# Rebalancing the first graph layer between gathered and projected chunks: block counts, buffer depths, pick placement, slot prefetch on the tensor engine, and scratch sharing in the setup phase

A Trainium2 kernel in raw Bass, reviewed for correctness before it was run.

## The reference

~~~python
import numpy as np
import jax
import jax.numpy as jnp
def _softmax(x, axis=-1):
    return jax.nn.softmax(x, axis=axis)
def _gelu(x):
    return jax.nn.gelu(x, approximate=True)
def _silu(x):
    return jax.nn.silu(x)
def _sigmoid(x):
    return jax.nn.sigmoid(x)
def _layernorm(x, axis=-1, eps=1e-05):
    m = jnp.mean(x, axis=axis, keepdims=True)
    v = jnp.var(x, axis=axis, keepdims=True)
    return (x - m) / jnp.sqrt(v + eps)
def _scatter_add(tgt, idx, src, axis=0):
    return tgt.at[idx].add(src)
def _segment_sum(src, seg, n):
    return jax.ops.segment_sum(src, seg, n)
kernel_name = 'mk_gnn_resnorm_d2_gnn_r8_336cfc'
def setup_inputs(seed: int=0):
    np.random.seed(seed)
    _w = jnp.asarray
    def _rec_inputs():
        import jax
        import jax.numpy as jnp
        _gk = jax.random.key(seed)
        x = -0.000202 + 1 * jax.random.normal(jax.random.fold_in(_gk, 1), (12500, 64), jnp.float32)
        src = jax.random.randint(jax.random.fold_in(_gk, 2), (400000,), 0, 12500, jnp.int32)
        dst = jnp.minimum((12500 * jax.random.uniform(jax.random.fold_in(_gk, 3), (400000,)) ** 2.0).astype(jnp.int32), 99999)
        _o = jnp.argsort(dst, stable=True)
        src = src[_o]
        dst = dst[_o]
        edge_attr_64 = -2.25437e-05 + 0.999858 * jax.random.normal(jax.random.fold_in(_gk, 12), (400000, 64), jnp.float32)
        edge_type_32 = jax.random.randint(jax.random.fold_in(_gk, 13), (400000,), 0, 32, jnp.int32)
        return (x, src, dst, edge_attr_64, edge_type_32)
    x, src, dst, edge_attr_64, edge_type_32 = _rec_inputs()
    def _L0_gnn_setup():
        import jax, jax.numpy as jnp
        import numpy as np
        NEG_SLOPE = 0.01
        N, E, D, R = (12500, 125000, 64, 32)
        key = jax.random.key(seed)
        ks = jax.random.split(key, 8)
        return {'nfeat': jax.random.normal(ks[0], (N, D), dtype=jnp.float32), 'efeat': jax.random.normal(ks[1], (E, D), dtype=jnp.float32), 'src': jax.random.randint(ks[2], (E,), 0, N, dtype=jnp.int32), 'dst': jax.random.randint(ks[3], (E,), 0, N, dtype=jnp.int32), 'etype': jax.random.randint(ks[4], (E,), 0, R, dtype=jnp.int32), 'relation_weight': jax.random.normal(ks[5], (R, D, D), dtype=jnp.float32) * 0.05, 'res_w1': jax.random.normal(ks[6], (D, D), dtype=jnp.float32) * 0.05, 'res_w2': jax.random.normal(ks[7], (D, D), dtype=jnp.float32) * 0.05}
    _L0_gnn_all = _L0_gnn_setup()
    _L0_gnn_in = {k: v for k, v in _L0_gnn_all.items() if k in ('relation_weight', 'res_w1', 'res_w2')}
    del _L0_gnn_all
    def _L1_gnn_setup():
        import jax, jax.numpy as jnp
        import numpy as np
        key = jax.random.key(seed)
        k1, k2, k3 = jax.random.split(key, 3)
        N_SRC, N_DST, E, D = (12500, 12500, 200000, 64)
        h = jax.random.normal(k1, (N_SRC, D), dtype=jnp.float32)
        src_idx = jax.random.randint(k2, (E,), 0, N_SRC, dtype=jnp.int32)
        dst_idx = jax.random.randint(k3, (E,), 0, N_DST, dtype=jnp.int32)
        return {'h': h, 'src_idx': src_idx, 'dst_idx': dst_idx, 'num_src': N_SRC, 'num_dst': N_DST}
    _L1_gnn_all = _L1_gnn_setup()
    _L1_gnn_in = {k: v for k, v in _L1_gnn_all.items() if k in ()}
    del _L1_gnn_all
    return {'x': x, 'src': src, 'dst': dst, 'edge_attr_64': edge_attr_64, 'edge_type_32': edge_type_32, 'L0_gnn_relation_weight': _L0_gnn_in['relation_weight'], 'L0_gnn_res_w1': _L0_gnn_in['res_w1'], 'L0_gnn_res_w2': _L0_gnn_in['res_w2']}
def reference(x, src, dst, edge_attr_64, edge_type_32, L0_gnn_relation_weight, L0_gnn_res_w1, L0_gnn_res_w2):
    import jax
    import jax.numpy as jnp
    def _L0_gnn_ref(nfeat, efeat, src, dst, etype, relation_weight, res_w1, res_w2):
        import jax, jax.numpy as jnp
        import numpy as np
        NEG_SLOPE = 0.01
        N, D = nfeat.shape
        h = nfeat
        h_proj = jnp.einsum('nd,rde->rne', h, relation_weight)
        t_r = h_proj[etype, src]
        h_r = h_proj[etype, dst]
        att = jnp.sum(t_r * jnp.tanh(h_r + efeat), axis=-1)
        seg_max = jax.lax.stop_gradient(jax.ops.segment_max(att, dst, num_segments=N))
        att_exp = jnp.exp(att - seg_max[dst])
        denom = jax.ops.segment_sum(att_exp, dst, num_segments=N)
        a = att_exp / denom[dst]
        msg = h[src] * a[:, None]
        h_nb = jax.ops.segment_sum(msg, dst, num_segments=N)
        out = jax.nn.leaky_relu((h + h_nb) @ res_w1.T, NEG_SLOPE) + jax.nn.leaky_relu(h * h_nb @ res_w2.T, NEG_SLOPE)
        return out
    def _L1_gnn_ref(h, src_idx, dst_idx, num_src, num_dst):
        import jax, jax.numpy as jnp
        import numpy as np
        ones = jnp.ones(src_idx.shape[0], dtype=h.dtype)
        out_deg = jnp.clip(jax.ops.segment_sum(ones, src_idx, num_segments=num_src), 1.0)
        in_deg = jnp.clip(jax.ops.segment_sum(ones, dst_idx, num_segments=num_dst), 1.0)
        norm_src = out_deg ** (-1.0)
        norm_dst = in_deg ** (-1.0)
        feat_src = h * norm_src[:, None]
        msgs = feat_src[src_idx]
        rst = jax.ops.segment_sum(msgs, dst_idx, num_segments=num_dst)
        return rst * norm_dst[:, None]
    x = _layernorm(x + _L0_gnn_ref(x, edge_attr_64, src, dst, edge_type_32, L0_gnn_relation_weight, L0_gnn_res_w1, L0_gnn_res_w2), axis=-1)
    x = _layernorm(x + _L1_gnn_ref(x, src, dst, 12500, 12500), axis=-1)
    return x
_drawn_inputs = setup_inputs
def setup_inputs(seed=0):
    import zlib
    import numpy as np
    out = dict(_drawn_inputs(seed))
    spreads = {}
    factors = {}
    for name, (base, spread) in spreads.items():
        noise = np.random.default_rng([zlib.crc32(name.encode()), seed]).standard_normal(out[name].shape)
        drawn = base * np.exp(spread * noise) if base else spread * noise
        out[name] = jnp.asarray(drawn.astype(out[name].dtype))
    for name, factor in factors.items():
        out[name] = (out[name] * factor).astype(out[name].dtype)
    return out
~~~

## The kernel before

This version passed the check below.

Parts that the change does not touch are left out, as marked.

~~~python
import concourse.bass as bass
from concourse import mybir
from contextlib import ExitStack
F32 = mybir.dt.float32
BF16 = mybir.dt.bfloat16
I32 = mybir.dt.int32
U8 = mybir.dt.uint8
ALU = mybir.AluOpType
ACT = mybir.ActivationFunctionType
AX = mybir.AxisListType
P = 128
N, E, D, R = 12500, 400000, 64, 32
T = E // P
G = 25
CHUNKS = T // G
PAIRS = CHUNKS // 2
NB = -(-N // P)
NPAD = NB * P
TAILROWS = N - (NB - 1) * P
GB = 7
GROUPS = NB // GB
PB = 2 * GB
W = D + 1
RW = D + 2
BIG = 1.0e30
EPS = 1.0e-5
SLOPE = 0.01
PAIR_ROWS = R // 2
VECS = 3
KEYS = 4 * R
MT = 5 * G
FAR = 55
TPP = (CHUNKS - FAR) // 5
TILES = P * TPP
WINDOWS = NPAD // 4
STEPS = TILES - 1 + N // 4
K = 15
PER = 6
BLOCKS = PER * FAR
UC = -(-(BLOCKS * K + 1) // P)
KSLOTS, WSLOTS = 4, 3
MADE = "made by the program itself, in these bounds"
assert T * P == E and NB * P >= N and G * CHUNKS == T and GB * GROUPS == NB and GROUPS % 2 == 0
assert KEYS == P and BLOCKS * K >= STEPS and FAR % 5 == 0 and FAR % 2 == 1 and PER % 2 == 0 and PER % WSLOTS == 0
def later(count):
    return not (isinstance(count, int) and count == 0)
def in_rows(v, rows, n):
    flat = v if len(v.shape) == 2 else v.rearrange("p w t -> p (w t)")
    return flat[:, 0:rows * (1 + n)].rearrange("p (w t) -> p w t", t=1 + n)
class Steps:
    def __init__(self, engine, sem):
# ... lines 52 to 68 left out
def wide_of(v, n=D):
    return v.unsqueeze(2).to_broadcast([P, v.shape[1], n])
def attention_nodes(nc, sb, ps, sem, res_w1, res_w2, x, xs, ident, iota_row, pool_past, node_end, valid, key, tail,
                    count_s, sums0, ytab):
    with ExitStack() as c:
        DEEP = 4
# ... lines 75 to 94 left out
        BANK = 512
# ... lines 96 to 102 left out
        def by_group(v, n):
            return v.rearrange("p (s b) d -> p s b d", s=n)
        def wide_by_group(v, n, width):
            return v.rearrange("p (s b) -> p s b", s=n).unsqueeze(3).to_broadcast([P, n, GB, width])
        def in_banks(v, n, width):
            return v[:, 0:n, 0:GB * width].rearrange("p s (b d) -> p s b d", d=width)
        rows_in = [sem(c, f"rows_in{s}") for s in range(DEEP)]
        y_out = [sem(c, f"y_out{s}") for s in range(2)]
# ... lines 111 to 124 left out
        ALL = len(turns)
# ... lines 126 to 128 left out
        with nc.Block() as block:
# ... lines 130 to 154 left out
            def _(dve):
                link = Steps(dve, vstep)
                SETUP = 2
# ... lines 158 to 346 left out
def mean_nodes(nc, sb, ps, sem, xs, iota_row, pool_past, node_end, valid, key, tail, count_d, sums1, out):
    with ExitStack() as c:
# ... lines 349 to 365 left out
        with nc.Block() as block:
            @block.sync
            def _(sp):
# ... lines 369 to 377 left out
                n0 = (GROUPS - 1) * GB * P
                sp.dma_start(out[n0:n0 + (GB - 1) * P, :].rearrange("(b j) d -> j b d", j=P), y[:, 1, 0:GB - 1, :]).then_inc(y_out[1], 16)
                sp.dma_start(out[(NB - 1) * P:N, :], y[0:TAILROWS, 1, GB - 1, :]).then_inc(y_out[1], 16)
                sp.wait_ge(y_out[0], 16 * (GROUPS // 2))
# ... lines 382 to 386 left out
            def _(dve):
                link = Steps(dve, vstep)
                SETUP, PER_PAIR = 2, 2 * 8
                def stage(g, s):
                    nc.vector.tensor_copy(idx[:, s, :], node_end[:, bass.ds(g * GB, GB)]).then_inc(staged, 1)
                nc.vector.memset(eps[:, :], EPS).then_inc(eps_ready, 1)
                link.then(nc.vector.tensor_copy(shifted[:, :], key[:, :]))
# ... lines 394 to 456 left out
def gnn_program(nc, x, src, dst, edge_attr, etype, rel_w, res_w1, res_w2, out):
    ctx = ExitStack()
    with ctx:
        def sb(c, name, shape, dt=F32):
            return c.enter_context(nc.sbuf_tensor(name, shape, dt))
        def ps(c, name, shape):
            return c.enter_context(nc.psum_tensor(name, shape, F32))
        def sem(c, name):
            return c.enter_context(nc.semaphore(name))
        table = nc.dram_tensor("table", ((NPAD + 4 * 3) * PAIR_ROWS, VECS * D), F32).ap()
        sums0 = nc.dram_tensor("sums0", (E, RW), F32).ap()
        sums1 = nc.dram_tensor("sums1", (E, D), F32).ap()
        ytab = nc.dram_tensor("ytab", (NPAD, D), F32).ap()
        table_vec = table.rearrange("a (b d) -> (a b) d", b=VECS)
        tile_keys = nc.dram_tensor("tile_keys", (TILES, MT), F32).ap()
        step_keys = nc.dram_tensor("step_keys", (UC * P, MT), U8).ap()
        cum_list = nc.dram_tensor("cum_list", (16 + UC * P,), I32).ap()
        pe_list = nc.dram_tensor("pe_list", (BLOCKS * 16,), U8).ap()
        sp_list = nc.dram_tensor("sp_list", (BLOCKS * 2,), I32).ap()
        proj_d = nc.dram_tensor("proj_d", (P, TILES + 16, D), F32).ap()
# ... lines 477 to 517 left out
        with ExitStack() as c1:
            SLOTS = 4
            POOL_DUP, ACT_DUP = 6, 3
            DVE_DUP = PAIR_ROWS - POOL_DUP - ACT_DUP
            FIRST = 4
            C0 = FAR * G
            xs = sb(c1, "x_by_part", [P, NB, D])
            w_all = sb(c1, "w_all", [P, 2, 8, D])
# ... lines 526 to 529 left out
            QUART = R * D // 4
# ... lines 531 to 535 left out
            LAST, CUT = N - (P - 1) * NB, P - 16
# ... lines 537 to 547 left out
            BLANK = 12 * PAIR_ROWS * VECS * D // P
            LP, LB = BLOCKS // 5, 5
            TILE_OF = T // MT
            SEARCH = 14
            NK = TPP * MT
# ... lines 553 to 570 left out
            base = sb(c1, "base", [P, UC])
            kk = sb(c1, "kk", [P, UC, MT])
            kk8 = sb(c1, "kk8", [P, UC, MT], U8)
            cum_at = sb(c1, "cum_at", [LP, 3, LB, K], I32)
            block_no = sb(c1, "block_no", [LP, LB])
            pe_rows = sb(c1, "pe_rows", [LP, LB, 16], U8)
            sp_rows = sb(c1, "sp_rows", [LP, LB, 2], I32)
            first_low = sb(c1, "first_low", [P, TILE_OF], I32)
            first_high = sb(c1, "first_high", [P, TILE_OF], I32)
            node_low = kk[:, :, :].rearrange("p u e -> p (u e)")[:, 0:TILE_OF * P // 2].bitcast(BF16).rearrange("p (k j) -> p k j", j=P)
            node_high = sb(c1, "node_high", [P, TILE_OF, NB], BF16)
            ps_n = ps(c1, "ps_n", [P, 3, NB])
            node_marks = sb(c1, "node_marks", [P, NB])
            all_n = sb(c1, "all_n", [P, NB])
            node_cum = sb(c1, "node_cum", [P, NB])
            last_tile = sb(c1, "last_tile", [P, NB])
            last_i = sb(c1, "last_i", [P, NB], I32)
# ... lines 588 to 602 left out
            def opening(engine, step, reads_x=True):
# ... lines 604 to 607 left out
                if reads_x:
                    engine.wait_ge(x_in, 48)
            def part(engine, step, n0, n1):
                with engine.Fori(n0, n1) as i:
                    for s in range(SLOTS):
                        step(SLOTS * i + s, s, i)
# ... lines 614 to 616 left out
            END = NB // SLOTS
            with nc.Block() as block:
                @block.sync
                def _(sp):
# ... lines 621 to 632 left out
                    def store(b, s, i):
                        sp.wait_ge(dup_ready, b + 1)
                        for k in range(4):
                            sp.wait_ge(taken[k], b + 1)
                        sp.dma_start(table_by_part[:, bass.ds(b, 1), :],
                                     rows[:, s:s + 1, :, :].rearrange("p o r c -> p o (r c)")).then_inc(stored[s], 16)
                    opening(sp, store, False)
                    sp.dma_start(src_sb[:, 0:T], src_v).then_inc(idx_in, 16)
                    with nc.allow_non_contiguous_dma(reason="one number of each partition"):
# ... lines 642 to 663 left out
                    sp.wait_ge(lists_out, 32)
                    sp.dma_start(pe_tab[:, :], pe_list.unsqueeze(0)).then_inc(lists_in, 16)
                    sp.dma_start(sp_tab[:, :], sp_list.unsqueeze(0)).then_inc(lists_in, 16)
                    part(sp, store, 20, END)
# ... lines 668 to 676 left out
                def _(pool):
# ... lines 678 to 681 left out
                    def duplicate(b, s, i):
                        if later(b):
                            pool.wait_ge(xbT_ready, b)
                        pool.sem_inc(pool_past, 1)
                        pool.tensor_copy(xb[:, :, :], xs[:, bass.ds(b, 1), :].to_broadcast([P, 2, D])).then_inc(xb_ready, 1)
                        if later(i):
                            pool.wait_ge(stored[s], 16 * i)
                        pool.sem_inc(pool_past, 1)
                        pool.tensor_copy(rows[:, s, PAIR_ROWS - POOL_DUP:PAIR_ROWS, D:2 * D],
                                         xs[:, bass.ds(b, 1), :].to_broadcast([P, POOL_DUP, D])).then_inc(dup_ready, 1)
                    opening(pool, duplicate)
                    pool.iota(tile_no[:, :], [[1, TPP]], base=1, channel_multiplier=TPP,
# ... lines 694 to 779 left out
                def _(dve):
# ... lines 781 to 823 left out
                    link.then(nc.vector.tensor_scalar(first_high[:, :], firsts, 7, None, ALU.logical_shift_right))
                    nc.vector.tensor_tensor(node_low[:, :, :], iota_row[:, 0:P].unsqueeze(1).to_broadcast([P, TILE_OF, P]),
                                            first_low[:, :].unsqueeze(2).to_broadcast([P, TILE_OF, P]), ALU.is_equal)
                    nc.vector.tensor_tensor(node_high[:, :, :], iota_row[:, 0:NB].unsqueeze(1).to_broadcast([P, TILE_OF, NB]),
                                            first_high[:, :].unsqueeze(2).to_broadcast([P, TILE_OF, NB]), ALU.is_equal).then_inc(hots_ready, 1)
                    part(dve, quarters, 6, 8)
                    dve.wait_ge(marks_mm, 1)
# ... lines 831 to 859 left out
                    dve.wait_ge(kk_in, 16 * UC)
                    link.then(nc.vector.tensor_tensor(kk[:, :, :], kk[:, :, :], base[:, :].unsqueeze(2).to_broadcast([P, UC, MT]), ALU.subtract))
                    nc.vector.tensor_scalar(kk8[:, :, :], kk[:, :, :], 0.0, float(KEYS + 1), ALU.max, ALU.min).then_inc(kk_ready, 1)
                    def search(q):
                        at = slice(q * SEARCH, (q + 1) * SEARCH)
                        dve.wait_ge(iota_done, 6)
                        dve.wait_ge(dst_in[q % 2], 16 * SEARCH * (q // 2 + 1))
                        link.then(nc.vector.tensor_tensor(upto_node[:, :, :], found_dst[:, q % 2, :, :],
                                                          node_no[:, at].unsqueeze(2).to_broadcast([P, SEARCH, MT]), ALU.is_le))
                        nc.vector.tensor_reduce(in_tile[:, at], upto_node[:, :, :], AX.X, ALU.add).then_inc(searched, 1)
                    search(0)
                    for q, (n0, n1) in enumerate(((17, 18), (18, 19), (19, 20), (20, 22), (22, 23)), 1):
                        part(dve, quarters, n0, n1)
                        search(q)
                    part(dve, quarters, 23, END)
                    closing(quarters)
                    search(6)
                    dve.wait_ge(searched, 7)
# ... lines 878 to 885 left out
                def _(act):
# ... lines 887 to 891 left out
                    def quarters(b, s, i):
                        if not (isinstance(b, int) and b == NB - 1):
                            take_x(b + 1, (s + 1) % 2, (s + 1) % SLOTS)
                        take_out(act, nc.scalar.copy, 1, b, s, i)
                        nc.scalar.copy(rows[:, s, DVE_DUP:DVE_DUP + ACT_DUP, D:2 * D],
                                       xs[:, bass.ds(b, 1), :].to_broadcast([P, ACT_DUP, D]))
                        take_out(act, nc.scalar.copy, 3, b, s, i)
                    take_x(0, 0, 0)
# ... lines 900 to 902 left out
        with ExitStack() as c2:
# ... lines 904 to 912 left out
            WH = (W + 1) // 2
            BANK = 512
# ... lines 915 to 964 left out
            EARLY = 16
            LAST = ((0, EARLY), (EARLY, G))
# ... lines 967 to 971 left out
            with nc.Block() as block:
                @block.sync
                def _(sp):
                    def load(c, s):
                        sp.dma_start(ef[:, s, :, :], edges[:, bass.ds(c * G, G), :]).then_inc(ef_in[s], 16)
                    def inputs(b, k):
                        g0 = nc.values_load(sp_tab[0:1, bass.ds(2 * b, 1)], engines=[mybir.EngineType.SP],
                                            min_val=0, max_val=N // 4 - 1, skip_runtime_bounds_check_because=MADE)
                        if not isinstance(b, int) or b >= WSLOTS:
                            sp.wait_ge(found_mm, b - WSLOTS + 1)
                            sp.sem_inc(sp_past, 1)
                        for h in range(2):
                            sp.dma_start(win[64 * h:64 * h + 64, k, :, :],
                                         windows[:, bass.ds(g0, K), 2 * h * D:(2 * h + 1) * D]).then_inc(win_in[k], 16)
                    def keys(b, slot):
                        sp.dma_start(keyb[:, slot, :],
                                     step_list[bass.ds((b * K + 1) * MT, K * MT)].unsqueeze(0).to_broadcast([P, K * MT])).then_inc(key_in[slot], 16)
                    def outputs(b, k):
                        i0 = nc.values_load(sp_tab[0:1, bass.ds(2 * b + 1, 1)], engines=[mybir.EngineType.SP],
# ... lines 991 to 996 left out
                        sp.dma_start(proj_d[:, bass.ds(i0, K + 1), :],
                                     found[:, k, :].rearrange("p (i d) -> p i d", d=D)).then_inc(found_out, 16)
                    def far(c, s):
                        for j in range(PER):
                            b = PER * c + j
# ... lines 1002 to 1012 left out
                    def projected(c, s, k, c5):
                        sp.wait_ge(slot_ready, c + 1)
                        sp.sem_inc(sp_past, 1)
                        sp.dma_start(gd[:, s, :, :], proj_v[:, bass.ds(k, 1), G * c5:G * c5 + G, :].rearrange("p o e d -> p (o e) d")).then_inc(pd_in[s], 16)
                    load(0, 0)
                    load(1, 1)
# ... lines 1019 to 1027 left out
                    for k in range(KSLOTS):
                        sp.wait_ge(key_in[k], 16 * len(range(k, BLOCKS + 2, KSLOTS)))
                    def near(n, m):
                        c, s = FAR + 10 * n + m, (m + 1) % 2
# ... lines 1032 to 1036 left out
                    for m in range(10):
                        near(0, m)
                    with sp.Fori(1, (CHUNKS - FAR) // 10) as n:
                        for m in range(10):
                            near(n, m)
                @block.gpsimd
                def _(pool):
                    def gather(c, s, both, early=G):
                        pool.wait_ge(slot_ready, c + 1)
                        pool.sem_inc(pool_past, 1)
                        for g in range(G):
# ... lines 1048 to 1050 left out
                            if both:
                                pool.indirect_dma_start(
                                    out=gd[:, s, g, :], out_offset=None, in_=table_vec,
                                    in_offset=bass.IndirectOffsetOnAxis(ap=idx_d[:, s, g:g + 1], axis=0)).then_inc(gd_in[s], 16)
                    with pool.Fori(0, FAR // 2) as i:
                        gather(2 * i, 0, True)
                        gather(2 * i + 1, 1, True)
                    gather(FAR - 1, 0, True)
                    gather(FAR, 1, False)
                    with pool.Fori(FAR // 2 + 1, PAIRS) as i:
                        gather(2 * i, 0, False)
                        gather(2 * i + 1, 1, False)
                    gather(CHUNKS - 1, 0, False, early=EARLY)
                @block.vector
                def _(dve):
                    link_far, link_near, plan = Steps(dve, vstep), Steps(dve, vstep_near), Steps(dve, pstep)
                    SETUP, FAR_STEPS, NEAR_STEPS = 4, 12, 11
# ... lines 1068 to 1074 left out
                    def low_hots(c, link):
                        if later(c):
                            dve.wait_ge(onehot_ready, c)
                        at = bass.ds(c * G, G)
                        nc.vector.tensor_scalar(digit[:, 0, :], src_sb[:, at], P - 1, None, ALU.bitwise_and)
                        link.then(nc.vector.tensor_scalar(digit[:, 1, :], src_sb[:, at], 7, None, ALU.logical_shift_right))
# ... lines 1081 to 1090 left out
                    assert link_far.n == SETUP
                    def picks(c, s, i, j):
                        b, k, at = PER * c + j, j % WSLOTS, PER * s + j
                        dve.wait_ge(key_in[at % KSLOTS], 16 * (2 * PER // KSLOTS * i + at // KSLOTS + 1))
                        if j >= WSLOTS or later(c):
                            dve.wait_ge(found_mm, b - WSLOTS + 1)
                        nc.vector.tensor_tensor(pick[:, k, :], keyb[:, at % KSLOTS, :], lane_ps.to_broadcast([P, K * MT]),
                                                ALU.is_equal).then_inc(pick_ready, 1)
                    def front(c, s, i, link, far=False):
                        if far:
                            picks(c, s, i, 0)
                        at = bass.ds(c * G, G)
                        at_d = bass.ds(c * G + 1, G)
                        nc.vector.tensor_copy(side, odd[:, s, :])
                        link.then(nc.vector.tensor_tensor(same[:, :], dst_sb[:, at_d], dst_sb[:, at], ALU.is_equal))
                        link.then(nc.vector.tensor_scalar(gap[:, :], same[:, :], -1.0, BIG, ALU.add, ALU.mult))
                        if far:
                            picks(c, s, i, 1)
                    def back(c, s, i, link, far=False, t0=0, t1=G, before=G):
                        n, k = t1 - t0, c + (1 if t0 else 0)
                        arg_t, att_t = gd[:, s, t0:t1, :] if far else arg_ps[:, t0:t1, :], att[:, t0:t1]
                        add_t, run_t = in_rows(add, W, n), in_rows(run, W, n)
                        if far:
                            dve.wait_ge(ef_in[s], 16 * (i + 1))
                            dve.wait_ge(gd_in[s], 16 * G * (i + 1))
                            nc.vector.tensor_tensor(arg_t, arg_t, ef[:, s, t0:t1, :], ALU.add).then_inc(tanh_arg, 1)
                        else:
                            if not t0:
                                dve.wait_ge(ef_taken, c - FAR + 1)
                            dve.wait_ge(pd_in[s], 16 * (i - (FAR // 2 - s)))
                            nc.vector.tensor_tensor(arg_t, arg_t, gd[:, s, t0:t1, :], ALU.add).then_inc(tanh_arg, 1)
                        if far:
                            picks(c, s, i, 2)
                        go_on = not (isinstance(c, int) and c == CHUNKS - 1)
                        vec = gs[:, s, t0:t1, :].rearrange("p g (c d) -> p g c d", c=2)
                        mask = side[:, t0:t1].unsqueeze(2).to_broadcast([P, n, D])
                        dve.wait_ge(spare_ready, k + 1)
                        nc.vector.tensor_copy(add_t[:, 0:WH, 0], in_rows(run, W, before)[:, 0:WH, before])
                        link.then(nc.vector.copy_predicated(vec[:, :, 1, :], mask, vec[:, :, 0, :]))
                        nc.vector.tensor_copy(add_t[:, WH:W, 0], in_rows(run, W, before)[:, WH:W, before])
                        link.then(nc.vector.copy_predicated(vec[:, :, 0, :], mask, prod[:, t0:t1, :]))
                        if far:
                            picks(c, s, i, 3)
                        dve.wait_ge(tanh_done, k + 1)
                        nc.vector.tensor_tensor(prod[:, t0:t1, :], arg_t, vec[:, :, 0, :], ALU.mult).then_inc(prod_done, 1)
                        if later(k):
                            dve.wait_ge(rows_ready, k)
                        if not t0:
                            nc.vector.tensor_copy(mx[:, 0:1], mx[:, G:G + 1])
                        dve.wait_ge(prod_done, k + 1)
                        nc.vector.tensor_reduce(att_t, prod[:, t0:t1, :], AX.X, ALU.add).then_inc(att_done, 1)
                        dve.wait_ge(att_done, k + 1)
                        link.then(nc.vector.tensor_tensor_scan(mx[:, 1 + t0:1 + t1], gap[:, t0:t1], att_t, mx[:, t0:t0 + 1], ALU.add, ALU.max))
                        link.then(nc.vector.tensor_tensor(ex_in[:, 0, t0:t1], att_t, mx[:, 1 + t0:1 + t1], ALU.subtract))
                        link.then(nc.vector.tensor_tensor(ex_in[:, 1, t0:t1], mx[:, t0:t1], gap[:, t0:t1], ALU.add))
                        nc.vector.tensor_tensor(ex_in[:, 1, t0:t1], ex_in[:, 1, t0:t1], mx[:, 1 + t0:1 + t1], ALU.subtract).then_inc(exp_arg, 1)
                        if far:
                            picks(c, s, i, 4)
                        dve.wait_ge(keep_ready, k + 1)
                        nc.vector.tensor_copy(add_t[:, D, 1:], weight[:, t0:t1])
                        link.then(nc.vector.tensor_tensor(
                            add_t[:, 0:D, 1:].rearrange("p d t -> p t d"), gs[:, s, t0:t1, D:2 * D],
                            weight[:, t0:t1].unsqueeze(2).to_broadcast([P, n, D]), ALU.mult))
                        for w0, w1 in ((0, WH), (WH, W)):
                            last = nc.vector.tensor_tensor_scan(run_t[:, w0:w1, :].rearrange("p w t -> p (w t)"),
                                                                keep[:, 0:(w1 - w0) * (1 + n)],
                                                                add_t[:, w0:w1, :].rearrange("p w t -> p (w t)"),
                                                                0.0, ALU.mult, ALU.add)
                        last.then_inc(run_ready, 1)
                        if go_on:
                            edge_rows(link, c + 2, s, far)
                        if far:
                            picks(c, s, i, 5)
                        if go_on:
                            low_hots(c + 1, link)
                            high_hots()
                    def far_chunk(c, s, i):
                        link_far.at(SETUP + c * FAR_STEPS)
                        front(c, s, i, link_far, True)
                        back(c, s, i, link_far, True)
                        assert link_far.n == FAR_STEPS, link_far.n
                    def near_chunk(c, s, i):
                        link_near.at((c - FAR) * NEAR_STEPS)
                        front(c, s, i, link_near)
                        back(c, s, i, link_near)
# ... lines 1176 to 1215 left out
                    far_chunk(1, 1, 0)
                    with dve.Fori(1, FAR // 2) as i:
                        far_chunk(2 * i, 0, i)
                        far_chunk(2 * i + 1, 1, i)
                    far_chunk(FAR - 1, 0, FAR // 2)
                    near_chunk(FAR, 1, FAR // 2)
                    with dve.Fori(FAR // 2 + 1, PAIRS - 1) as i:
                        near_chunk(2 * i, 0, i)
                        near_chunk(2 * i + 1, 1, i)
                    near_chunk(CHUNKS - 3, 0, PAIRS - 1)
                    link_near.at((CHUNKS - 2 - FAR) * NEAR_STEPS)
                    front(CHUNKS - 2, 1, PAIRS - 1, link_near)
                    back(CHUNKS - 2, 1, PAIRS - 1, link_near)
                    counts()
                    front(CHUNKS - 1, 0, PAIRS, link_near)
                    for t0, t1 in LAST:
                        back(CHUNKS - 1, 0, PAIRS, link_near, False, t0, t1, before=t0 or G)
                    tails()
                @block.scalar
                def _(act):
                    def take_found(b, k):
                        act.wait_ge(found_mm, b + 1)
                        if later(b) and later(b - 1):
                            act.wait_ge(found_out, 16 * (b - 1))
                        nc.scalar.copy(found[:, k, :], acc[k]).then_inc(found_ready, 1)
# ... lines 1241 to 1244 left out
                    def chunk(c, s, i, far=False, t0=0, t1=G, follows=None):
                        n, k = t1 - t0, c + (1 if t0 else 0)
                        arg_t = gd[:, s, t0:t1, :] if far else arg_ps[:, t0:t1, :]
                        run_t, keep_t = in_rows(run, W, n), in_rows(keep, WH, n)
                        if far:
                            if later(c):
                                take_found(PER * c - 1, 1)
                            take_found(PER * c, 0)
                        if t0:
                            act.wait_ge(gs_rest, 16 * n)
                        else:
                            act.wait_ge(gs_in[s], 16 * (G * i + t1))
                        if later(k):
                            act.wait_ge(att_done, k)
                        nc.scalar.copy(prod[:, t0:t1, :], gs[:, s, t0:t1, D:2 * D]).then_inc(spare_ready, 1)
                        act.wait_ge(tanh_arg, k + 1)
                        nc.scalar.activation(arg_t, arg_t, ACT.Tanh).then_inc(tanh_done, 1)
                        if far:
                            take_found(PER * c + 1, 1)
                        act.wait_ge(exp_arg, k + 1)
                        nc.scalar.activation(weight[:, t0:t1], ex_in[:, 0, t0:t1], ACT.Exp)
                        nc.scalar.activation(decay[:, t0:t1], ex_in[:, 1, t0:t1], ACT.Exp).then_inc(decay_done, 1)
                        act.wait_ge(decay_done, k + 1)
                        if n < G:
                            nc.scalar.copy(keep_t[:, :, 0], zero[:, 0:WH])
                        nc.scalar.copy(keep_t[:, :, 1:],
                                       decay[:, t0:t1].unsqueeze(1).to_broadcast([P, WH, n])).then_inc(keep_ready, 1)
                        if far:
                            take_found(PER * c + 2, 0)
                        if follows:
                            take_ef(*follows)
                        act.wait_ge(run_ready, k + 1)
                        if later(i):
                            act.wait_ge(stored[s], 16 * i)
                        nc.scalar.copy(rowbuf[:, s, t0:t1, 0:W], run_t[:, :, 1:].rearrange("p w t -> p t w"))
                        nc.scalar.copy(rowbuf[:, s, t0:t1, W], mx[:, 1 + t0:1 + t1]).then_inc(rows_ready, 1)
                        act.wait_ge(rows_ready, k + 1)
                        act.dma_start(sums0_v[:, bass.ds(c * G + t0, n), :], rowbuf[:, s, t0:t1, :]).then_inc(stored[s], 16)
                        if far:
                            take_found(PER * c + 3, 1)
                            take_found(PER * c + 4, 0)
                    chunk(0, 0, 0, True)
                    chunk(1, 1, 0, True)
                    with act.Fori(1, FAR // 2) as i:
                        chunk(2 * i, 0, i, True)
                        chunk(2 * i + 1, 1, i, True)
                    chunk(FAR - 1, 0, FAR // 2, True)
                    take_found(BLOCKS - 1, 1)
                    act.wait_ge(found_ready, BLOCKS)
                    take_ef(FAR, 1, FAR // 2)
                    chunk(FAR, 1, FAR // 2, follows=(FAR + 1, 0, FAR // 2 + 1))
                    with act.Fori(FAR // 2 + 1, PAIRS) as i:
                        chunk(2 * i, 0, i, follows=(2 * i + 1, 1, i))
                        chunk(2 * i + 1, 1, i, follows=(2 * i + 2, 0, i + 1))
                    for t0, t1 in LAST:
                        chunk(CHUNKS - 1, 0, PAIRS, False, t0, t1)
                    act.wait_ge(ex_arg, 1)
                    nc.scalar.activation(small[:, 1:2], small[:, 3:4], ACT.Exp).then_inc(ex_done, 1)
                    act.wait_ge(stored[0], 16 * (PAIRS + 2))
                    act.wait_ge(stored[1], 16 * PAIRS)
                @block.tensor
                def _(pe):
                    pe.wait_ge(init_done, 1)
                    nc.tensor.matmul(hist, zero[:, 0:P], zero[:, 0:NB], start=True, stop=False)
                    def histogram(c):
                        pe.wait_ge(onehot_ready, c + 1)
                        for g in range(G):
                            last = nc.tensor.matmul(hist, lo[:, g, :], hi[:, g, :], start=False, stop=False)
                        last.then_inc(onehot_used, 1)
                    def walk(c, j):
                        b, k, w = PER * c + j, j % 2, j % WSLOTS
                        _, slots = nc.values_load_multi_w_load_instructions(
                            pe_tab[0:1, bass.ds(16 * b, 16)], engines=[mybir.EngineType.PE], min_val=0, max_val=K,
                            skip_runtime_bounds_check_because=MADE)
                        if j >= 2 or later(c):
                            pe.wait_ge(found_ready, b - 1)
                        for h in range(2):
                            nc.tensor.matmul(acc[k][:, h * BANK:(h + 1) * BANK], zero[:, 0:P], zero[:, :], start=True, stop=False)
                        pe.wait_ge(win_in[w], 32 * (PER // WSLOTS * c + j // WSLOTS + 1))
                        pe.wait_ge(pick_ready, b + 1)
                        for t in range(K):
                            at_w = nc.s_assert_within(slots[0] - slots[t] + t, 0, K - 1, skip_runtime_bounds_check_because=MADE) if t else 0
                            nc.tensor.matmul(acc[k][0:MT, bass.ds(slots[t] * D, D)], pick[:, w, t * MT:(t + 1) * MT],
                                             win[:, w, bass.ds(at_w, 1), :].rearrange("p o d -> p (o d)"), start=False, stop=False)
                        nc.tensor.matmul(acc[k][:, BANK:BANK + D], zero[:, 0:P], zero[:, 0:D], start=False, stop=True)
                        if j or later(c):
                            pe.wait_ge(found_ready, b)
                        nc.tensor.matmul(acc[k][:, 0:D], ident[:, :], found[:, 1 - k, bass.ds(slots[K] * D, D)],
                                         start=False, stop=True).then_inc(found_mm, 1)
                    histogram(0)
                    for j in range(PER):
                        walk(0, j)
                    with pe.Fori(1, FAR) as c:
                        histogram(c)
                        for j in range(PER):
                            walk(c, j)
                    with pe.Fori(FAR, CHUNKS) as c:
                        histogram(c)
                    nc.tensor.matmul(hist, zero[:, 0:P], zero[:, 0:NB], start=False, stop=True).then_inc(hist_done, 1)
                    pe.wait_ge(counted, 1)
                    nc.tensor.matmul(ps_in, steps[:, 0, :], ends[:, 1:], start=True, stop=False)
                    nc.tensor.matmul(ps_in, steps[:, 1, :], ends[:, 0:NB], start=False, stop=True).then_inc(count_mm, 1)
                    pe.wait_ge(tail_ready, 1)
                    nc.tensor.matmul(ps_wide[:, 0, :], wide[:, 0, :], ident[:, :], start=True, stop=True)
# ... lines 1349 to 1352 left out
        with ExitStack() as c4:
# ... lines 1354 to 1366 left out
            EARLY = 20
            LAST = ((0, EARLY), (EARLY, G))
            sums1_v = sums1.rearrange("(p t) w -> p t w", p=P)
            with nc.Block() as block:
# ... lines 1371 to 1384 left out
                def _(dve):
                    link = Steps(dve, vstep)
                    def stage(c, s):
                        nc.vector.tensor_copy(idx[:, s, :], src_sb[:, bass.ds(c * G, G)]).then_inc(slot_ready, 1)
                    stage(0, 0)
                    stage(1, 1)
                    nc.vector.memset(keep[:, :, 0], 0.0)
                    link.then(nc.vector.memset(run[:, :, G], 0.0))
                    def chunk(c, s, i, t0=0, t1=G, before=G):
# ... lines 1394 to 1396 left out
                        if not t0:
                            if later(c):
                                dve.wait_ge(keep_ready, c)
                            nc.vector.tensor_tensor(same[:, :], dst_sb[:, bass.ds(c * G + 1, G)], dst_sb[:, bass.ds(c * G, G)],
                                                    ALU.is_equal).then_inc(same_ready, 1)
                        if later(k):
# ... lines 1403 to 1422 left out
                def _(act):
                    def chunk(c, s, i, t0=0, t1=G):
# ... lines 1425 to 1439 left out
                        act.wait_ge(rows_ready, k + 1)
                        act.dma_start(sums1_v[:, bass.ds(c * G + t0, n), :], rowbuf[:, s, t0:t1, :]).then_inc(stored[s], 16)
                    chunk(0, 0, 0)
                    chunk(1, 1, 0)
# ... lines 1444 to 1451 left out
_INS = ['x', 'src', 'dst', 'edge_attr_64', 'edge_type_32', 'L0_gnn_relation_weight', 'L0_gnn_res_w1', 'L0_gnn_res_w2']
_OUTS = [((N, D), 'float32')]
def kernel(**inputs):
# ... lines 1455 to 1460 left out
    for name in _INS:
        a = _np.ascontiguousarray(inputs[name])
        arrays[f"in_{name}_dram"] = a
        args.append(nc.dram_tensor(f"in_{name}_dram", a.shape, _mybir.dt.from_np(a.dtype), kind="ExternalInput").ap())
    for i, (shape, dtype) in enumerate(_OUTS):
        dt = _mybir.dt.from_np(_np.dtype(dtype))
        args.append(nc.dram_tensor(f"out_{i}_dram", shape, dt, kind="ExternalOutput").ap())
# ... lines 1468 to 1471 left out
~~~

## The change

The change shortens the gathered part of the attention layer from 55 to 45 chunks and walks eight projection blocks per chunk instead of six, so that more edges use the cheaper projected path. Pick construction on VectorE is spread out and paced by gather completions, and ScalarE's evacuations are moved to match. TensorE loads the slot numbers of the next block between the matmuls of the current one, so that a walk does not begin with sixteen register loads. Space comes from two window and pick slots instead of three, and from placing `node_high` in the scratch of `kk`.

~~~diff
--- before.py
+++ after.py
@@ -28,18 +28,19 @@
 PAIR_ROWS = R // 2
 VECS = 3
 KEYS = 4 * R
 MT = 5 * G
-FAR = 55
+FAR = 45
 TPP = (CHUNKS - FAR) // 5
 TILES = P * TPP
 WINDOWS = NPAD // 4
 STEPS = TILES - 1 + N // 4
 K = 15
-PER = 6
+PER = 8
+PACE = (0, 17, 20, 23)
 BLOCKS = PER * FAR
 UC = -(-(BLOCKS * K + 1) // P)
-KSLOTS, WSLOTS = 4, 3
+KSLOTS, WSLOTS = 4, 2
 MADE = "made by the program itself, in these bounds"
 assert T * P == E and NB * P >= N and G * CHUNKS == T and GB * GROUPS == NB and GROUPS % 2 == 0
 assert KEYS == P and BLOCKS * K >= STEPS and FAR % 5 == 0 and FAR % 2 == 1 and PER % 2 == 0 and PER % WSLOTS == 0
 def later(count):
@@ -577,9 +578,9 @@
             sp_rows = sb(c1, "sp_rows", [LP, LB, 2], I32)
             first_low = sb(c1, "first_low", [P, TILE_OF], I32)
             first_high = sb(c1, "first_high", [P, TILE_OF], I32)
             node_low = kk[:, :, :].rearrange("p u e -> p (u e)")[:, 0:TILE_OF * P // 2].bitcast(BF16).rearrange("p (k j) -> p k j", j=P)
-            node_high = sb(c1, "node_high", [P, TILE_OF, NB], BF16)
+            node_high = kk[:, :, :].rearrange("p u e -> p (u e)")[:, TILE_OF * P // 2:TILE_OF * (P + NB) // 2].bitcast(BF16).rearrange("p (k j) -> p k j", j=NB)
             ps_n = ps(c1, "ps_n", [P, 3, NB])
             node_marks = sb(c1, "node_marks", [P, NB])
             all_n = sb(c1, "all_n", [P, NB])
             node_cum = sb(c1, "node_cum", [P, NB])
@@ -867,9 +868,9 @@
                         link.then(nc.vector.tensor_tensor(upto_node[:, :, :], found_dst[:, q % 2, :, :],
                                                           node_no[:, at].unsqueeze(2).to_broadcast([P, SEARCH, MT]), ALU.is_le))
                         nc.vector.tensor_reduce(in_tile[:, at], upto_node[:, :, :], AX.X, ALU.add).then_inc(searched, 1)
                     search(0)
-                    for q, (n0, n1) in enumerate(((17, 18), (18, 19), (19, 20), (20, 22), (22, 23)), 1):
+                    for q, (n0, n1) in enumerate(((17, 18), (18, 20), (20, 21), (21, 22), (22, 23)), 1):
                         part(dve, quarters, n0, n1)
                         search(q)
                     part(dve, quarters, 23, END)
                     closing(quarters)
@@ -1096,17 +1097,18 @@
                             dve.wait_ge(found_mm, b - WSLOTS + 1)
                         nc.vector.tensor_tensor(pick[:, k, :], keyb[:, at % KSLOTS, :], lane_ps.to_broadcast([P, K * MT]),
                                                 ALU.is_equal).then_inc(pick_ready, 1)
                     def front(c, s, i, link, far=False):
-                        if far:
-                            picks(c, s, i, 0)
                         at = bass.ds(c * G, G)
                         at_d = bass.ds(c * G + 1, G)
                         nc.vector.tensor_copy(side, odd[:, s, :])
                         link.then(nc.vector.tensor_tensor(same[:, :], dst_sb[:, at_d], dst_sb[:, at], ALU.is_equal))
                         link.then(nc.vector.tensor_scalar(gap[:, :], same[:, :], -1.0, BIG, ALU.add, ALU.mult))
                         if far:
-                            picks(c, s, i, 1)
+                            for j, g in enumerate(PACE):
+                                if g:
+                                    dve.wait_ge(gd_in[s], 16 * (G * i + g))
+                                picks(c, s, i, j)
                     def back(c, s, i, link, far=False, t0=0, t1=G, before=G):
                         n, k = t1 - t0, c + (1 if t0 else 0)
                         arg_t, att_t = gd[:, s, t0:t1, :] if far else arg_ps[:, t0:t1, :], att[:, t0:t1]
                         add_t, run_t = in_rows(add, W, n), in_rows(run, W, n)
@@ -1119,19 +1121,17 @@
                                 dve.wait_ge(ef_taken, c - FAR + 1)
                             dve.wait_ge(pd_in[s], 16 * (i - (FAR // 2 - s)))
                             nc.vector.tensor_tensor(arg_t, arg_t, gd[:, s, t0:t1, :], ALU.add).then_inc(tanh_arg, 1)
                         if far:
-                            picks(c, s, i, 2)
+                            picks(c, s, i, 4)
                         go_on = not (isinstance(c, int) and c == CHUNKS - 1)
                         vec = gs[:, s, t0:t1, :].rearrange("p g (c d) -> p g c d", c=2)
                         mask = side[:, t0:t1].unsqueeze(2).to_broadcast([P, n, D])
                         dve.wait_ge(spare_ready, k + 1)
                         nc.vector.tensor_copy(add_t[:, 0:WH, 0], in_rows(run, W, before)[:, 0:WH, before])
                         link.then(nc.vector.copy_predicated(vec[:, :, 1, :], mask, vec[:, :, 0, :]))
                         nc.vector.tensor_copy(add_t[:, WH:W, 0], in_rows(run, W, before)[:, WH:W, before])
                         link.then(nc.vector.copy_predicated(vec[:, :, 0, :], mask, prod[:, t0:t1, :]))
-                        if far:
-                            picks(c, s, i, 3)
                         dve.wait_ge(tanh_done, k + 1)
                         nc.vector.tensor_tensor(prod[:, t0:t1, :], arg_t, vec[:, :, 0, :], ALU.mult).then_inc(prod_done, 1)
                         if later(k):
                             dve.wait_ge(rows_ready, k)
@@ -1144,9 +1144,9 @@
                         link.then(nc.vector.tensor_tensor(ex_in[:, 0, t0:t1], att_t, mx[:, 1 + t0:1 + t1], ALU.subtract))
                         link.then(nc.vector.tensor_tensor(ex_in[:, 1, t0:t1], mx[:, t0:t1], gap[:, t0:t1], ALU.add))
                         nc.vector.tensor_tensor(ex_in[:, 1, t0:t1], ex_in[:, 1, t0:t1], mx[:, 1 + t0:1 + t1], ALU.subtract).then_inc(exp_arg, 1)
                         if far:
-                            picks(c, s, i, 4)
+                            picks(c, s, i, 5)
                         dve.wait_ge(keep_ready, k + 1)
                         nc.vector.tensor_copy(add_t[:, D, 1:], weight[:, t0:t1])
                         link.then(nc.vector.tensor_tensor(
                             add_t[:, 0:D, 1:].rearrange("p d t -> p t d"), gs[:, s, t0:t1, D:2 * D],
@@ -1159,12 +1159,14 @@
                         last.then_inc(run_ready, 1)
                         if go_on:
                             edge_rows(link, c + 2, s, far)
                         if far:
-                            picks(c, s, i, 5)
+                            picks(c, s, i, 6)
                         if go_on:
                             low_hots(c + 1, link)
                             high_hots()
+                        if far:
+                            picks(c, s, i, 7)
                     def far_chunk(c, s, i):
                         link_far.at(SETUP + c * FAR_STEPS)
                         front(c, s, i, link_far, True)
                         back(c, s, i, link_far, True)
@@ -1249,8 +1251,9 @@
                         if far:
                             if later(c):
                                 take_found(PER * c - 1, 1)
                             take_found(PER * c, 0)
+                            take_found(PER * c + 1, 1)
                         if t0:
                             act.wait_ge(gs_rest, 16 * n)
                         else:
                             act.wait_ge(gs_in[s], 16 * (G * i + t1))
@@ -1259,9 +1262,9 @@
                         nc.scalar.copy(prod[:, t0:t1, :], gs[:, s, t0:t1, D:2 * D]).then_inc(spare_ready, 1)
                         act.wait_ge(tanh_arg, k + 1)
                         nc.scalar.activation(arg_t, arg_t, ACT.Tanh).then_inc(tanh_done, 1)
                         if far:
-                            take_found(PER * c + 1, 1)
+                            take_found(PER * c + 2, 0)
                         act.wait_ge(exp_arg, k + 1)
                         nc.scalar.activation(weight[:, t0:t1], ex_in[:, 0, t0:t1], ACT.Exp)
                         nc.scalar.activation(decay[:, t0:t1], ex_in[:, 1, t0:t1], ACT.Exp).then_inc(decay_done, 1)
                         act.wait_ge(decay_done, k + 1)
@@ -1269,9 +1272,9 @@
                             nc.scalar.copy(keep_t[:, :, 0], zero[:, 0:WH])
                         nc.scalar.copy(keep_t[:, :, 1:],
                                        decay[:, t0:t1].unsqueeze(1).to_broadcast([P, WH, n])).then_inc(keep_ready, 1)
                         if far:
-                            take_found(PER * c + 2, 0)
+                            take_found(PER * c + 3, 1)
                         if follows:
                             take_ef(*follows)
                         act.wait_ge(run_ready, k + 1)
                         if later(i):
@@ -1280,10 +1283,11 @@
                         nc.scalar.copy(rowbuf[:, s, t0:t1, W], mx[:, 1 + t0:1 + t1]).then_inc(rows_ready, 1)
                         act.wait_ge(rows_ready, k + 1)
                         act.dma_start(sums0_v[:, bass.ds(c * G + t0, n), :], rowbuf[:, s, t0:t1, :]).then_inc(stored[s], 16)
                         if far:
-                            take_found(PER * c + 3, 1)
                             take_found(PER * c + 4, 0)
+                            take_found(PER * c + 5, 1)
+                            take_found(PER * c + 6, 0)
                     chunk(0, 0, 0, True)
                     chunk(1, 1, 0, True)
                     with act.Fori(1, FAR // 2) as i:
                         chunk(2 * i, 0, i, True)
@@ -1305,18 +1309,23 @@
                 @block.tensor
                 def _(pe):
                     pe.wait_ge(init_done, 1)
                     nc.tensor.matmul(hist, zero[:, 0:P], zero[:, 0:NB], start=True, stop=False)
-                    def histogram(c):
+                    def slot_of(b, t):
+                        return nc.values_load(pe_tab[0:1, bass.ds(16 * b + t, 1)], engines=[mybir.EngineType.PE], min_val=0, max_val=K,
+                                              skip_runtime_bounds_check_because=MADE)
+                    def histogram(c, ahead=False):
+                        slots = []
                         pe.wait_ge(onehot_ready, c + 1)
                         for g in range(G):
                             last = nc.tensor.matmul(hist, lo[:, g, :], hi[:, g, :], start=False, stop=False)
+                            if ahead and G - 18 <= g < G - 2:
+                                slots.append(slot_of(PER * c, g - (G - 18)))
                         last.then_inc(onehot_used, 1)
-                    def walk(c, j):
+                        return slots
+                    def walk(c, j, slots):
                         b, k, w = PER * c + j, j % 2, j % WSLOTS
-                        _, slots = nc.values_load_multi_w_load_instructions(
-                            pe_tab[0:1, bass.ds(16 * b, 16)], engines=[mybir.EngineType.PE], min_val=0, max_val=K,
-                            skip_runtime_bounds_check_because=MADE)
+                        ahead = []
                         if j >= 2 or later(c):
                             pe.wait_ge(found_ready, b - 1)
                         for h in range(2):
                             nc.tensor.matmul(acc[k][:, h * BANK:(h + 1) * BANK], zero[:, 0:P], zero[:, :], start=True, stop=False)
@@ -1325,20 +1334,25 @@
                         for t in range(K):
                             at_w = nc.s_assert_within(slots[0] - slots[t] + t, 0, K - 1, skip_runtime_bounds_check_because=MADE) if t else 0
                             nc.tensor.matmul(acc[k][0:MT, bass.ds(slots[t] * D, D)], pick[:, w, t * MT:(t + 1) * MT],
                                              win[:, w, bass.ds(at_w, 1), :].rearrange("p o d -> p (o d)"), start=False, stop=False)
+                            if j < PER - 1:
+                                ahead.append(slot_of(b + 1, t))
+                        if j < PER - 1:
+                            ahead.append(slot_of(b + 1, K))
                         nc.tensor.matmul(acc[k][:, BANK:BANK + D], zero[:, 0:P], zero[:, 0:D], start=False, stop=True)
                         if j or later(c):
                             pe.wait_ge(found_ready, b)
                         nc.tensor.matmul(acc[k][:, 0:D], ident[:, :], found[:, 1 - k, bass.ds(slots[K] * D, D)],
                                          start=False, stop=True).then_inc(found_mm, 1)
-                    histogram(0)
+                        return ahead
+                    slots = histogram(0, True)
                     for j in range(PER):
-                        walk(0, j)
+                        slots = walk(0, j, slots)
                     with pe.Fori(1, FAR) as c:
-                        histogram(c)
+                        slots = histogram(c, True)
                         for j in range(PER):
-                            walk(c, j)
+                            slots = walk(c, j, slots)
                     with pe.Fori(FAR, CHUNKS) as c:
                         histogram(c)
                     nc.tensor.matmul(hist, zero[:, 0:P], zero[:, 0:NB], start=False, stop=True).then_inc(hist_done, 1)
                     pe.wait_ge(counted, 1)
~~~

## The check

The check is the build for the chip, then a run in the instruction-level simulator with its race detector on. The run must end, and the outputs must be finite and agree with the reference within bounds. The ways it can end:

A. it passes
B. a data race: two accesses to the same memory (SBUF, PSUM or DRAM) that nothing orders, a PSUM bank conflict among them
C. a semaphore race: a wait that different increments can meet, or an increment or clear that is not ordered with a wait and can change what the wait sees
D. deadlock or hang: instructions wait on each other for ever, whether the build finds the cycle, the simulator stops, or the run times out
E. NaN or inf turns up in an output or on the way
F. wrong values: finite, but they differ from the reference by more than the check allows
G. a read of memory that was never written or still holds another tile's data, or an access out of bounds
H. the build refuses the kernel: no space, an operand or instruction that the hardware rules do not allow, or a check of the builder such as low-precision accumulation
I. the chip stops the program with an error

## The review, before the run

**Sizes.** `FAR = 45` gives `TPP = 16`, `TILES = 2048`, `STEPS = 2047 + 3125 = 5172` and `BLOCKS = 360`. `BLOCKS * K = 5400` covers the steps, and every assert holds. `UC = 43`, so `step_keys` has 5504 rows. Keys are loaded through block 361, whose last row is 5430. `(CHUNKS - FAR) // 10 = 8` is exact and `LP = 72` fits the partitions.

**Scratch sharing.** `kk` has 43*125 = 5375 words. `node_low` takes words 0 to 1600 and `node_high` 1600 to 2825, which is 2450 bf16 values = 25*98. The visible order (`hots_ready`, then `marks_mm`, then `kk_in`) protects `node_low` already. It protects `node_high` too, provided nothing later reads it. Some aliases may sit in hidden lines.

**Pick and window slots.** `picks` waits `found_mm >= b - WSLOTS + 1`, so block b-2 has finished before slot b%2 is rewritten. `inputs` uses the same rule.
- Key count: b = 16i + at, so b//4 + 1 = 4i + at//4 + 1, which matches `2 * PER // KSLOTS * i + at // KSLOTS + 1`.
- Window count: `PER // WSLOTS * c + j // WSLOTS + 1` = b//2 + 1. Correct.

**Deadlock over one far chunk.** Pick j needs walk j-2, and that walk needs `take_found` of j-3.
- Pick 3, before `tanh_arg`, needs take 0. ScalarE now does takes 0 and 1 before it waits on `gs_in`.
- Pick 4 needs take 1.
- Pick 5 follows `exp_arg` and needs take 2, which comes after Tanh and before that wait.
- Pick 6 follows `run_ready` and needs take 3, which comes before that wait.
- Pick 7 needs take 4, which follows `run_ready` and the row store.
- Picks 0 and 1 of the next chunk need takes 5 and 6, done at the end of the ScalarE chunk. Pick 2 needs take 7, first in the next chunk.

No cycle appears. `take_found` covers 8c-1 to 8c+6 with the right parity, and `take_found(BLOCKS - 1, 1)` closes with 359, which is odd. Where SP waits before reloading `ef` is not shown. A wait on `tanh_arg` before key j=3 is issued would hang, because four picks now precede `tanh_arg`.

**Histogram order.** Pick 7 now follows `high_hots()`. Histogram c+1 follows walk 7 on TensorE, so there is no cycle there.

**Setup searches.** Searches 2 and 3 move one group later. A hang needs GpSimd to wait for them before it has duplicated groups 19 and 20, and the block after each. Its schedule is hidden; the old spacing suggests it is further on by then.

**Slot prefetch.** `histogram` loads 16 values at g = 7 to 22, and each walk loads t = 0 to 14 and then K. Each load follows the last use of `slots[t]`, except that `slots[0]` and `slots[K]` stay live. About 17 values are live, against 16 before. `pe_tab` is U8 and was already read into registers through the multi-value call. The last walk returns an empty list that nobody uses.

**Accumulation and DVE chaining.** Walk's `found_ready` waits are unchanged. The moved picks write only `pick`, and neighbouring dependencies go through `link.then`. `picks` adds no link step, so `FAR_STEPS = 12` still holds.

**Near phase.** `pd_in[s]` waits 16*(i - (22 - s)). Chunk 45 gives 16 and chunk 46 gives 16. Correct.

**Least trusted place.** `dve.wait_ge(gd_in[s], 16 * (G * i + g))` with g = 17, 20, 23 waits for part of a group of 25 gathers that share one semaphore. The Trainium skill's DMA page says DMAs in flight are not ordered and that a shared count does not tell which one landed. In the last chunk the kernel avoids this, with `gs_rest`. Here no data hangs on the partial count. The read of `gd` still waits for the full `16 * G * (i + 1)`, so these waits only pace. The values are exact only if the race detector takes gathers of one queue in order, or ignores waits that protect nothing. That is the main open risk.

Chances: A 0.54, B 0.05, C 0.19, D 0.08, E 0.01, F 0.03, G 0.02, H 0.07, I 0.01.

Forecast: A.

## The result

The version failed with a semaphore race.

~~~text
SemaphoreRace: DVE (I-4933) waits for semaphore $154 gd_in0 >= 272, which can be met by Pool (I-4134) (incremented it to 16), Pool (I-4140) (incremented it to 32), Pool (I-4146) (incremented it to 48), Pool (I-4152) (incremented it to 64), Pool (I-4158) (incremented it to 80), Pool (I-4164) (incremented it to 96), Pool (I-4170) (incremented it to 112), Pool (I-4176) (incremented it to 128), Pool (I-4182) (incremented it to 144), Pool (I-4188) (incremented it to 160), Pool (I-4194) (incremented it to 176), Pool (I-4200) (incremented it to 192), Pool (I-4206) (incremented it to 208), Pool (I-4212) (incremented it to 224), Pool (I-4218) (incremented it to 240), Pool (I-4224) (incremented it to 256), Pool (I-4230) (incremented it to 272) and also by Pool (I-4176) (incremented it to 128), Pool (I-4182) (incremented it to 144), Pool (I-4188) (incremented it to 160), Pool (I-4194) (incremented it to 176), Pool (I-4200) (incremented it to 192), Pool (I-4206) (incremented it to 208), Pool (I-4212) (incremented it to 224), Pool (I-4218) (incremented it to 240), Pool (I-4224) (incremented it to 256), Pool (I-4230) (incremented it to 272), Pool (I-4236) (incremented it to 288), Pool (I-4242) (incremented it to 304), Pool (I-4248) (incremented it to 320), Pool (I-4254) (incremented it to 336) [cut]
~~~

## The repair

A later version passed the same check. Against the failing version:

~~~diff
--- before.py
+++ after.py
@@ -30,19 +30,18 @@
 KEYS = 4 * R
 MT = 5 * G
 FAR = 45
 TPP = (CHUNKS - FAR) // 5
 TILES = P * TPP
 WINDOWS = NPAD // 4
 STEPS = TILES - 1 + N // 4
 K = 15
 PER = 8
-PACE = (0, 17, 20, 23)
 BLOCKS = PER * FAR
 UC = -(-(BLOCKS * K + 1) // P)
 KSLOTS, WSLOTS = 4, 2
 MADE = "made by the program itself, in these bounds"
 assert T * P == E and NB * P >= N and G * CHUNKS == T and GB * GROUPS == NB and GROUPS % 2 == 0
 assert KEYS == P and BLOCKS * K >= STEPS and FAR % 5 == 0 and FAR % 2 == 1 and PER % 2 == 0 and PER % WSLOTS == 0
 def later(count):
     return not (isinstance(count, int) and count == 0)
 def in_rows(v, rows, n):
@@ -1098,21 +1097,19 @@
                         nc.vector.tensor_tensor(pick[:, k, :], keyb[:, at % KSLOTS, :], lane_ps.to_broadcast([P, K * MT]),
                                                 ALU.is_equal).then_inc(pick_ready, 1)
                     def front(c, s, i, link, far=False):
                         at = bass.ds(c * G, G)
                         at_d = bass.ds(c * G + 1, G)
                         nc.vector.tensor_copy(side, odd[:, s, :])
                         link.then(nc.vector.tensor_tensor(same[:, :], dst_sb[:, at_d], dst_sb[:, at], ALU.is_equal))
                         link.then(nc.vector.tensor_scalar(gap[:, :], same[:, :], -1.0, BIG, ALU.add, ALU.mult))
                         if far:
-                            for j, g in enumerate(PACE):
-                                if g:
-                                    dve.wait_ge(gd_in[s], 16 * (G * i + g))
+                            for j in range(4):
                                 picks(c, s, i, j)
                     def back(c, s, i, link, far=False, t0=0, t1=G, before=G):
                         n, k = t1 - t0, c + (1 if t0 else 0)
                         arg_t, att_t = gd[:, s, t0:t1, :] if far else arg_ps[:, t0:t1, :], att[:, t0:t1]
                         add_t, run_t = in_rows(add, W, n), in_rows(run, W, n)
                         if far:
                             dve.wait_ge(ef_in[s], 16 * (i + 1))
                             dve.wait_ge(gd_in[s], 16 * G * (i + 1))
                             nc.vector.tensor_tensor(arg_t, arg_t, ef[:, s, t0:t1, :], ALU.add).then_inc(tanh_arg, 1)
~~~

## Which parts matter

Each of these was run through the same check:

- only the part of the repair at lines 1107 to 1109 (from `for j, g in enumerate(PACE):`) of the failing version: passed the check

## Why

The fault is the pacing wait that the change put into `front`:

`for j, g in enumerate(PACE):` with `dve.wait_ge(gd_in[s], 16 * (G * i + g))`, where `PACE = (0, 17, 20, 23)`.

On the Pool side `gather` issues `G` = 25 indirect DMAs into `gd[:, s, g, :]` for a far chunk. Each ends in `.then_inc(gd_in[s], 16)`. The printed lines show a wait on `slot_ready` before the batch and no wait between one `gd` gather and the next, though three lines of the loop body are left out.

The tool names `gd_in0 >= 272`. Since 272 = 16 * (25 * 0 + 17), this is `s = 0`, `i = 0`, `g = 17`: the first nonzero pace in chunk 0.

The batch takes the semaphore from 0 to 400. Any 17 of the 25 completions bring the count to 272, and 17 increments by one set of gathers are as good as 17 by another.

The tool prints two such sets. The first runs from Pool I-4134 (to 16) through I-4230 (to 272), which is the first 17 gathers. The second starts at I-4176 (to 128), the eighth gather, and runs at least to I-4254 (to 336), the twenty-first, where the text is cut. Seventeen gathers from the eighth would end at the twenty-fourth, but that end is not printed. In the second set some late gathers have finished while the first seven need not have.

The wait can thus be met by different increments, which is a semaphore race whether or not data depends on it. The paces 20 and 23 have the same shape (320 and 368 in this batch). The printed message shows only the first.

The older wait in `back`, `dve.wait_ge(gd_in[s], 16 * G * (i + 1))`, differs in kind. It asks for the whole batch, so only all 25 increments meet it. It stands in the version that passed.

The repair replaces the paced loop by `for j in range(4):` and keeps `picks(c, s, i, j)`. The run of that part alone passed, so it decides the matter. Deleting the `PACE` constant has nothing to do with it: once the loop is gone nothing shown uses the name, and the part run passed with it still defined.

The repair is a cure, because the ambiguous waits no longer exist. It loses no protection. `picks` reads `keyb` and writes `pick`, and has its own waits on `key_in` and `found_mm`. In the printed lines the gathered `gd` of a far chunk is read by VectorE behind the full-batch wait in `back`, and by ScalarE behind `tanh_arg`, which follows that wait. What is given up is the pacing, and its effect on time is not run.

The passing part run also clears the rest of the change for this check: `FAR = 45`, eight blocks per chunk, two window and pick slots, the moved `take_found` calls, the slot prefetch on TensorE and the shared `kk` scratch.

The evidence does not settle why the second set begins at the eighth gather, nor whether a pace built on separate semaphores for the first 17, 20 and 23 gathers would pass (not run).

## On a chip

Probably no harm to the values: the 25 gathers bring the count past 272 whatever their order, `picks` does not read `gd`, and the read of `gd` waits for the full batch, so only the moment at which a pick starts would vary. This rests on the code and on the Trainium skill's page "DMA: Bandwidth & Descriptors", which says that an intermediate count does not tell which bytes have landed; no chip run is shown.

## The review in hindsight

The review found the exact line and its weakness, named it as the least trusted place, and still forecast A with C at 0.19. The step that went wrong is the weight given to this argument: "Here no data hangs on the partial count. The read of `gd` still waits for the full `16 * G * (i + 1)`, so these waits only pace."

The data argument is true, but it answers whether the values are right, not whether the wait is ambiguous. The review left open that the detector might take gathers of one queue in order, or "ignores waits that protect nothing". A semaphore race is a wait that different increments can meet, and that definition does not ask what the wait protects.

The review had already stated that DMAs in flight are not ordered. From there the count was enough: 25 gathers on one semaphore, a wait for 17 of them, so more than one set of 17 meets it. The contrast with `gs_rest`, which the review also noted, pointed the same way: for the last chunk, which takes its first `EARLY` edges apart, the kernel has a separate semaphore for the rest.

The other closings, on deadlock order, slot counts and scratch sharing, agree with the passing run of the part.

## What to carry to other kernels

When a wait is added on a semaphore that several DMAs in flight increment, ask whether its threshold needs every increment that can have been issued by the time the wait is met, those issued after the wait began included. A threshold inside a batch can be met by different subsets, and the race detector refused it here although the wait served only for pacing. The Trainium skill's page "DMA: Bandwidth & Descriptors" advises one semaphore for each slot in flight, because a shared count does not tell which transfer landed. Judge such a wait apart from the question of whether data depends on it.
